# A change to a kernel

A Trainium2 kernel in raw Bass for eight cores. Each change is traced through the code before it is run; then its result is given, and at the end why.

## The inputs

From the reference program:

~~~python
kernel_name = 'mk_early_fusion_d1_tok_img1024_r4_94bd29'
~~~

The reference program's inputs, by name, type and shape, before any split over the cores:

~~~text
x: float32 [32, 3, 96, 96]
txt: float32 [32, 32, 256]
L0_tok_W: float32 [256, 768]
L0_tok_b: float32 [256]
L0_tok_pos_embd: float32 [1, 36, 256]
L0_attn_Wqkv: float32 [768, 256]
L0_attn_Wg: float32 [16, 256]
L0_attn_bg: float32 [16]
L0_attn_Wb: float32 [16, 256]
L0_attn_bb: float32 [16]
L0_attn_Wout: float32 [256, 256]
L0_ffn_router_w: float32 [256, 8]
L0_ffn_w1: float32 [8, 256, 256]
L0_ffn_w2: float32 [8, 256, 256]
L0_ffn_shared_gate_up: float32 [256, 512]
L0_ffn_shared_down: float32 [256, 256]
L0_ffn_shared_gate_w: float32 [256, 1]
~~~

## The kernel

This version passes the check below. Parts that the changes do not touch are left out, as marked.

~~~python
from contextlib import ExitStack
import concourse.bass as bass
from concourse import mybir
F32 = mybir.dt.float32
I32 = mybir.dt.int32
U32 = mybir.dt.uint32
ALU = mybir.AluOpType
ACT = mybir.ActivationFunctionType
AX = mybir.AxisListType
P = 128
CORES = 8
B_ALL = 32
B = B_ALL // CORES
D = 256
KD = D // P
H, DH = 16, 16
# ... lines 17 to 19 left out
KP = PD // P
E = 8
# ... lines 22 to 24 left out
STEPS = (PATCHES, TXT)
TILES = len(STEPS)
TOK = tuple(B * s for s in STEPS)
TOK_MAX = max(TOK)
PARTS = tuple(-(-t // P) for t in TOK)
DIMS = DH // KD
SUB = tuple(t // n for t, n in zip(TOK, PARTS))
C = 4
HALVES = 2
ROWS = DH // HALVES
LANES = B * H
assert HALVES * LANES == P
QUAD = H * HALVES
QUADS = P // QUAD
TURNS = ROWS // QUADS
CHUNKS = tuple(s // C for s in STEPS)
CHUNK0 = (0, CHUNKS[0])
# ... lines 42 to 45 left out
KEYS_END, QUERIES_END = (NEWTON, NEWTON + ROOT_STEPS), (NEWTON + ROOT_STEPS,) * TILES
RSTD_BANK, GATE_BANK, PAIR_BANK, QK_BANK = (4, 6), (7, 7), (0, 0), (5, 7)
PAIRS_AT = (0, CHUNKS[0] * KK)
NORMS_AT = ((0, STEPS[0]), (2 * STEPS[0], 2 * STEPS[0] + STEPS[1]))
NORMS = 2 * sum(STEPS)
FIRST_NORMS = STEPS[0]
# ... lines 52 to 60 left out
PIECE = KP // PIECES
UNITS = E + 2
UP_BANKS = 3
SUMS_AT = (9,)
FIRST_DOWN = (4, 5, 0, 6, 1, 2, 3, 7, E)
DOWN_BEFORE = 6
EARLY = (2, 4)
LAST_UP = (0, 1, 2, 3, 4, E, E + 1, 5, 6, 7)
LAST_HIDDEN = tuple(u for u in LAST_UP if u <= E)
LAST_DOWN = (0, 1, 2, 3, 4, E, 5, 6, 7)
LAST_BANKS = (1, 2, 3, 4)
# ... lines 72 to 81 stand in the diff
def group_no(i, grp):
    return sum(len(g) for g in GROUPS[:i]) + grp
def cell_end(i, grp):
    a, b = GROUPS[i][grp]
    return min(b, a + CELL_MOST)
def largest_group(solves):
    return max(GROUPS[i][grp][1] - GROUPS[i][grp][0] for i, grp in solves)
def group_of(i, c):
    return next(n for n, (a, b) in enumerate(GROUPS[i]) if a <= c < b)
SUMS = (((0, 4), (4, 7)), ((0, 4),))
SUM_END = tuple(g[-1][1] for g in SUMS)
SUM0 = (0, len(SUMS[0]))
READS = 2
OLAST0 = (0, CHUNKS[0] - SUM_END[0])
WARM_PIECE, WARM_MEAN = (9, 2, 3), 2
WARM_OUT, WARM_TURN, WARM_NORM = 10, 3, 5
# ... lines 98 to 109 stand in the diff
    with ExitStack() as ctx:
        def sb(name, shape, dt=F32):
            return ctx.enter_context(nc.sbuf_tensor(name, shape, dt))
        def per_tile(name, shape_of, dt=F32):
            return [sb(f"{name}{i}", shape_of(i), dt) for i in range(TILES)]
        def sem(name):
            return ctx.enter_context(nc.semaphore(name))
        cst = sb("cst", [P, CONSTS])
        patch_room = sb("patch_room", [P, KP * (D + TOK[0])])
# ... lines 119 to 144 left out
        def heads(n, i, order="p (b k t) -> p b k t"):
            at = KD * (n * TOK[i] + (5 * TOK[0] if i else 0))
            return heads_room[:, at:at + KD * TOK[i]].rearrange(order, b=B, k=KD)
        q_s, k_s, q_sq, k_sq = ([heads(n, i) for i in range(TILES)] for n in range(4))
        v_s = [heads(4, i, "p (k b t) -> p k b t") for i in range(TILES)]
        kk_prod = per_tile("kk_prod", lambda i: [P, B, KD, CHUNKS[i], KK])
        qk_prod = per_tile("qk_prod", lambda i: [P, B, KD, CHUNKS[i], QK])
# ... lines 152 to 154 left out
        kin, qin = (per_tile(n, lambda i: [P, DH, STEPS[i]]) for n in ("kin", "qin"))
        vin = per_tile("vin", lambda i: [P, STEPS[i], ROWS])
        n2, inv, newt = (sb(n, [P, NORMS]) for n in ("n2", "inv", "newt"))
        bits = sb("bits", [P, FIRST_NORMS], I32)
        key_norms = [inv[:, NORMS_AT[i][0]:NORMS_AT[i][0] + STEPS[i]] for i in range(TILES)]
        query_norms = [inv[:, NORMS_AT[i][1]:NORMS_AT[i][1] + STEPS[i]] for i in range(TILES)]
        beta_v = per_tile("beta_v", lambda i: [P, STEPS[i]])
        gam = per_tile("gam", lambda i: [P, CHUNKS[i], C, C + 1])
        gi = per_tile("gi", lambda i: [P, CHUNKS[i], C, C])
        beta_i = per_tile("beta_i", lambda i: [P, CHUNKS[i], C])
        first_k, first_q = (per_tile(n, lambda i: [P, CHUNKS[i], C]) for n in ("first_k", "first_q"))
        bgi, gq = (per_tile(n, lambda i: [P, CHUNKS[i], C, C]) for n in ("bgi", "gq"))
        A = per_tile("A", lambda i: [P, CHUNKS[i], C, C])
        X = per_tile("X", lambda i: [P, CHUNKS[i], C, ROWS + DH])
        dve_room = sb("dve_room", [P, largest_group(DVE_SOLVES), C - 1, ROWS + DH])
        pool_room = sb("pool_room", [P, largest_group(POOL_SOLVES), C - 1, ROWS + DH])
        kend = per_tile("kend", lambda i: [P, CHUNKS[i], DH, C])
        qdec = per_tile("qdec", lambda i: [P, CHUNKS[i], DH, C])
        PQ = per_tile("PQ", lambda i: [P, CHUNKS[i], C, C])
        S = sb("S", [P, sum(CHUNKS), ROWS, DH])
        prod = sb("prod", [P, ROWS, C, DH + 1])
        W = per_tile("W", lambda i: [P, CHUNKS[i], ROWS, C])
        terms = sb("terms", [P, ROWS, DH, C + 1])
        read = sb("read", [P, max(CHUNKS), DH + C, ROWS, C])
        def read_slots(i, c):
            flat = read[:, c].rearrange("p x r k -> p (x r k)")
            if c < SUM_END[i]:
                return flat.rearrange("p (x r k) -> p x r k", r=ROWS, k=C)
            return flat.rearrange("p (r k x) -> p x r k", r=ROWS, k=C)
        o_lane = per_tile("o_lane", lambda i: [P, ROWS, STEPS[i]])
# ... lines 185 to 202 left out
        hs = [room[:, 0:(E + 1) * KD * TOK[i]].rearrange("p (e k t) -> p e k t", e=E + 1, k=KD)
              for i, room in enumerate((heads_room, patch_room))]
# ... lines 205 to 207 left out
        bank = [ctx.enter_context(nc.psum_tensor(f"bank{n}", [P, 512], F32)) for n in range(8)]
        VAR, RSTD, LOGITS = TOK_MAX, 256, 400
        def stats(phase, i):
            return bank[5 if (phase, i) == (0, 1) else 0]
        def kk_sums(i):
            return bank[PAIR_BANK[i]][:, PAIRS_AT[i]:PAIRS_AT[i] + CHUNKS[i] * KK]
        def qk_sums(i):
            return bank[QK_BANK[i]][:, 0:CHUNKS[i] * QK]
        def cell_operands(i, grp):
            a, b = GROUPS[i][grp][0], cell_end(i, grp)
# ... lines 218 to 223 stand in the diff
            a, b = LANE_DIMS[i][part]
            return bank[n][:, 0:KD * (b - a) * STEPS[i]].rearrange("p (k j t) -> p k j t", k=KD, j=b - a)
        def value_block(i):
            return bank[VALUE_BANK][:, 0:KD * QUADS * STEPS[i]].rearrange("p (k r t) -> p k r t", k=KD, r=QUADS)
        def by_batch(n, i):
            return bank[n][:, 0:KD * TOK[i]].rearrange("p (k b t) -> p k b t", k=KD, b=B)
        (ld_const, ld_wk, ld_wvg, ld_wq, ld_txt, ld_out, ld_router, ld_up, ld_down, ld_shared) = (
            sem(n) for n in ("ld_const", "ld_wk", "ld_wvg", "ld_wq", "ld_txt", "ld_out", "ld_router",
                             "ld_up", "ld_down", "ld_shared"))
        comb_stored, comb_in = sem("comb_stored"), sem("comb_in")
        ld_patch = [sem(f"ld_patch{n}") for n in range(PIECES)]
        ld_wpatch = [sem(f"ld_wpatch{n}") for n in range(PIECES)]
        out_stored = [sem(f"out_stored{i}") for i in range(TILES)]
        (pe_patch, pe_mean, pe_var, pe_rstd, pe_k, pe_q, pe_gate, pe_v, pe_klanes, pe_vlanes, pe_qlanes, pe_n2, pe_kk, pe_qk, pe_lane_rstd, pe_sums, pe_turned, pe_wout,
         pe_router, pe_up, pe_down, pe_last_down, pe_h1) = (
            sem(n) for n in ("pe_patch", "pe_mean", "pe_var", "pe_rstd", "pe_k", "pe_q", "pe_gate", "pe_v", "pe_klanes", "pe_vlanes",
                             "pe_qlanes", "pe_n2",
# ... lines 241 to 250 stand in the diff
                             "pool_xk", "pool_solve", "pool_X", "pool_kend", "pool_gq", "pool_qdec", "pool_read",
                             "pool_hw"))
        (dve_const, dve_h, dve_xc, dve_vare, dve_x2, dve_kkp, dve_n2, dve_z, dve_newton, dve_beta, dve_gi, dve_bgi,
         dve_first, dve_A, dve_xk, dve_solve, dve_X, dve_PQ, dve_prod, dve_w, dve_terms, dve_S, dve_o,
         dve_h1, dve_lg, dve_z9, dve_route, dve_comb, dve_hprod, dve_hw, dve_out, dve_scaled, dve_acc) = (
            sem(n) for n in ("dve_const", "dve_h", "dve_xc", "dve_vare", "dve_x2", "dve_kkp", "dve_n2", "dve_z",
                             "dve_newton", "dve_beta", "dve_gi", "dve_bgi", "dve_first", "dve_A", "dve_xk", "dve_solve",
                             "dve_X", "dve_PQ", "dve_prod", "dve_w", "dve_terms", "dve_S", "dve_o",
                             "dve_h1", "dve_lg", "dve_z9", "dve_route", "dve_comb", "dve_hprod", "dve_hw",
                             "dve_out", "dve_scaled", "dve_acc"))
# ... lines 261 to 267 stand in the diff
                eng.wait_ge(dve_first, i + 1)
                eng.tensor_tensor(X[i][:, a:b, :, ROWS:], kin[i].rearrange("p j (n c) -> p n c j", c=C)[:, a:b],
                                  first_k[i][:, a:b].unsqueeze(3).to_broadcast([P, b - a, C, DH]), ALU.mult)\
                   .then_inc(keys_done, 1)
            def product(s):
                left = C - 1 - s
                if s == 0:
# ... lines 275 to 285 stand in the diff
                eng.wait_ge(product_done, at * (C - 1) + s + 1)
                eng.tensor_tensor(X[i][:, a:b, s + 1:C], X[i][:, a:b, s + 1:C], room[:, 0:b - a, 0:left],
                                  ALU.subtract).then_inc(done, 1)
            return [keys] + [part for s in range(C - 1) for part in (lambda s=s: product(s), lambda s=s: subtract(s))]
        def key_products(eng, i, done):
            eng.wait_ge(act_k, i + 1)
            k = k_s[i].rearrange("p b k (n c) -> p (b k) n c", c=C)
            out = kk_prod[i][:].rearrange("p b k n s -> p (b k) n s")
            for c in range(1, C):
                at = c * (c - 1) // 2
                eng.tensor_tensor(out[:, :, :, at:at + c],
                                  k[:, :, :, c:c + 1].to_broadcast([P, B * KD, CHUNKS[i], c]), k[:, :, :, 0:c],
                                  ALU.mult).then_inc(done, 1)
        @block.sync
        def _(sp):
            for n in range(PIECES):
                at = slice(n * PIECE, (n + 1) * PIECE)
                sp.dma_start(xin[:, at], patches[:, at]).then_inc(ld_patch[n], 16)
# ... lines 304 to 306 left out
            sp.wait_ge(pe_qk, TILES)
# ... lines 308 to 315 left out
            sp.wait_ge(pe_v, TILES)
            sp.wait_ge(comb_stored, 16)
            sp.dma_start(wq_room[:, 0:(E + 1) * TOK[0]], comb_d.rearrange("t e -> (t e)").unsqueeze(0)
                         .to_broadcast([P, (E + 1) * TOK[0]])).then_inc(comb_in, 16)
            for i in range(TILES):
# ... lines 321 to 325 left out
            for i in range(TILES):
                sp.wait_ge(out_stored[i], 16)
        @block.tensor
        def _(pe):
            def matmuls(dst, pairs, done=None):
                for n, (l, r) in enumerate(pairs):
                    mm = pe.matmul(dst, l, r, start=(n == 0), stop=(n == len(pairs) - 1))
                if done is not None:
                    mm.then_inc(done, 1)
# ... lines 335 to 340 left out
            def attended_means(i):
                matmuls(bank[4][:, 0:TOK[i]],
# ... lines 343 to 351 left out
            def deviations(i):
                s = SUB[i]
                pe.wait_ge(pool_rstd, norm_no(1, i) + 1)
                for part in range(PARTS[i]):
                    matmuls(stats(1, i)[:, RSTD + part * s:RSTD + (part + 1) * s],
                            [(rstd[i][:, part:part + 1].to_broadcast([s, P]), ident[0:s, 0:s])],
                            pe_rstd if part == PARTS[i] - 1 else None)
# ... lines 359 to 361 left out
            def lane_deviations(i):
                t, s = STEPS[i], SUB[i]
                def of(col):
                    def pairs(b):
                        part, first = divmod(b * t, s)
                        return [(col[:, part:part + 1].to_broadcast([s, QUAD]), ident[0:s, first:first + t])]
# ... lines 368 to 374 left out
            def project(i, m, blk):
                t, first = TOK[i], m * D + blk * P
# ... lines 377 to 387 left out
            def gates(i):
# ... lines 389 to 393 left out
                for m in range(2):
                    first = 3 * D + m * QUAD
# ... lines 396 to 400 left out
            def key_lanes(i, part):
# ... lines 402 to 406 left out
                else:
                    pe.wait_ge(act_k, TILES)
                    pe.wait_ge(v_in, TILES)
                dims_by_lane(i, part, KEY_BANK, k_s[i], pe_klanes)
            def query_lanes(i, part):
                if i == 0 and part == 0:
                    pe.wait_ge(act_qsq, TILES)
                elif i == 0:
                    pe.wait_ge(act_ksq, TILES)
                else:
                    pe.wait_ge(act_q, TILES)
                    pe.wait_ge(q_in, 1)
                dims_by_lane(i, part, QUERY_BANK, q_s[i], pe_qlanes)
            def dims_by_lane(i, part, banks, of, done):
# ... lines 421 to 426 left out
                mm.then_inc(done, 1)
# ... lines 428 to 435 left out
            def key_products(i):
                pe.wait_ge((dve_kkp, pool_kkp)[i], C - 1)
                if i == 1:
                    pe.wait_ge(dve_A, C - 1)
# ... lines 440 to 443 left out
            def other_norms(i, m, done=None):
# ... lines 445 to 447 left out
                at = NORMS_AT[i][m] - FIRST_NORMS
                head_sums(bank[NORM_BANK[1]][:, at:at + STEPS[i]], lambda b, blk: (k_sq, q_sq)[m][i][:, b, blk], done)
            def query_products(i):
                pe.wait_ge(pool_qkp, (i + 1) * C)
                if i == 0:
                    pe.wait_ge(dve_vare, TILES)
                else:
                    pe.wait_ge(dve_z, TILES)
                head_sums(qk_sums(i), lambda b, blk: qk_prod[i][:, b, blk].rearrange("p n s -> p (n s)"), pe_qk)
            def output_sums(i, n):
                a, b = SUMS[i][n]
                pe.wait_ge(pool_read, READS * (CHUNK0[i] + b))
                if n:
                    pe.wait_ge(act_sums, SUM0[i] + n)
# ... lines 462 to 466 left out
            def heads_turned(i):
                pe.wait_ge(act_sums, SUM0[i] + len(SUMS[i]))
                pe.wait_ge(dve_o, OLAST0[i] + CHUNKS[i] - SUM_END[i])
                by_turn = bank[4][:, 0:TURNS * TOK[i]].rearrange("p (q b t) -> p q b t", q=TURNS, b=B)
# ... lines 471 to 476 left out
            def attention_out(i):
                t = TOK[i]
                pe.wait_ge(act_turned, i + 1)
                pe.wait_ge(act_centred, TURNS)
                for blk in range(KD):
                    matmuls(bank[7][:, blk * t:(blk + 1) * t],
                            [(wo[:, n, blk * P:(blk + 1) * P], o_heads[i][:, n]) for n in range(TURNS)],
                            pe_wout if blk == KD - 1 else None)
            def router(i):
# ... lines 486 to 491 left out
                for part in range(PARTS[i]):
                    at = LOGITS + part * 16
                    matmuls(bank[LOGITS_BANK[i]][0:s, at:at + E + 1],
# ... lines 495 to 508 left out
            def first_up(u):
                if u < UP_BANKS:
                    pe.wait_ge(dve_terms, CHUNKS[0])
                    pe.wait_ge((q_in, q_in, k_in)[u], LANES_DONE[1])
                else:
# ... lines 514 to 516 left out
                    else:
                        pe.wait_ge(act_hs, old + 1)
                if u < EARLY[0]:
                    pe.wait_ge(dve_xc, norm_no(1, 0) + 1)
                else:
                    pe.wait_ge(dve_x2, 1)
                up(0, u, bank[1 + u % UP_BANKS], xc[0] if u < EARLY[0] else x2[0])
            def down(n):
                e, t = FIRST_DOWN[n], TOK[0]
# ... lines 526 to 532 stand in the diff
                    pe.wait_ge(dve_hw, e - POOL_WEIGHTS + 1)
                for blk in range(KD):
                    cols = slice(blk * P, (blk + 1) * P)
                    for f in range(KD):
                        mm = pe.matmul(bank[5 + blk][:, 0:t], wd[:, e, f, cols] if e < E else wsd[:, f, cols],
                                       hs[0][:, e, f, :], start=(n == 0 and f == 0), stop=(n == E and f == KD - 1))
                if n == E:
                    mm.then_inc(pe_down, 1)
            def last_up(n):
                u = LAST_UP[n]
                if n < len(LAST_BANKS):
                    if LAST_BANKS[n] == 4:
                        pe.wait_ge(dve_h1, TILES)
                    if n == 0:
                        pe.wait_ge(act_hs, E + 1)
                        pe.wait_ge(dve_hprod, 1)
                else:
# ... lines 550 to 552 left out
                    elif old == E + 1:
                        pe.wait_ge(dve_hprod, TILES)
                    else:
                        pe.wait_ge(act_hs, E + 2 + LAST_HIDDEN.index(old))
                if u < EARLY[1]:
                    pe.wait_ge(dve_xc, norm_no(1, 1) + 1)
                else:
                    pe.wait_ge(dve_x2, TILES)
                up(1, u, bank[LAST_BANKS[n % len(LAST_BANKS)]], xc[1] if u < EARLY[1] else x2[1])
            def last_down(n):
# ... lines 563 to 567 left out
                if e == E:
                    pe.wait_ge(dve_hprod, TILES)
                else:
                    pe.wait_ge(act_hs, E + 2 + LAST_HIDDEN.index(e))
                matmuls(bank[5 + n % 2][0:TOK[1], 0:D],
                        [(hprod[1][:, f, :] if e == E else hs[1][:, e, f, :],
                          wd[:, e, f, :] if e < E else wsd[:, f, :]) for f in range(KD)], pe_last_down)
            def last_tokens_turned():
                for blk in range(KD):
                    tr = pe.transpose(bank[7][0:TOK[1], blk * P:(blk + 1) * P], h1[1][:, blk, :], ident)
                tr.then_inc(pe_h1, 1)
            def warm(n):
                for _ in range(n):
                    pe.matmul(bank[3][:, 0:P], mean_w[:], mean_w[:], start=True, stop=True)
# ... lines 582 to 675 left out
        def _(act):
            act.preload_act_table_set("silu_and_others")
            for n in range(PIECES):
                at = slice(n * PIECE, min((n + 1) * PIECE, KP - 1))
                act.dma_start(wp[:, at], w_patch[:, at]).then_inc(ld_wpatch[n], 16)
# ... lines 681 to 683 left out
            def squares(phase, i):
                n = norm_no(phase, i)
                act.wait_ge(dve_xc, n + 1)
                act.activation(sq[i][:], xc[i][:], ACT.Square).then_inc(act_sq, 1)
            def deviations(i):
                act.wait_ge(dve_x2, i + 1)
                act.activation(rstd_all[i][:], stats(1, i)[:, RSTD:RSTD + TOK[i]], ACT.Copy).then_inc(act_rstd, 1)
            def lane_deviations(i):
                t = STEPS[i]
                sums = bank[RSTD_BANK[i]]
                act.wait_ge(pe_lane_rstd, i + 1)
                act.activation(rstd_l[i][:], sums[:, 0:t], ACT.Copy).then_inc(act_lane_rstd, 1)
# ... lines 696 to 701 left out
            def projected(dst, at, i, ready, done):
                act.wait_ge(ready, i + 1)
                act.activation(dst[i].rearrange("p b k t -> p k b t"), by_batch(at, i), ACT.Copy).then_inc(done, 1)
# ... lines 705 to 712 left out
            def values(i):
                act.wait_ge(pe_v, i + 1)
                act.activation(v_s[i], by_batch(VALUE_BANK, i), ACT.Copy).then_inc(act_v, 1)
            def lanes(dst, i, part, banks, ready, done):
                act.wait_ge(ready, (i and LANES_DONE[i - 1]) + part + 1)
                by_dim = dst[i][:].rearrange("p (k j) t -> p k j t", k=KD)
                act.activation(by_dim[:, :, slice(*LANE_DIMS[i][part])], lane_block(banks[i][part], i, part), ACT.Copy)\
                   .then_inc(done, 1)
# ... lines 721 to 724 left out
            def value_lanes(i):
                act.wait_ge(pe_vlanes, i + 1)
                act.activation(vin[i][:].rearrange("p t (k r) -> p k r t", k=KD), value_block(i), ACT.Copy)\
                   .then_inc(v_in, 1)
            def gates(i):
# ... lines 730 to 735 left out
                act.activation(gate[i][:], gate_t[i][:], ACT.Copy, scale=0.5, bias=0.5).then_inc(act_gate, 1)
            def decay(i, c):
                g = CHUNK0[i] + c
                if g == sum(CHUNKS) - 1:
# ... lines 740 to 742 left out
                act.activation(terms[:, :, :, C], S[:, g], ACT.Copy, scale=gam[i][:, c, C - 1, 0:1])\
                   .then_inc(act_decay, 1)
            def negated_values(i, c):
                g = CHUNK0[i] + c
                grp = group_of(i, c)
                if (i, grp) in DVE_SOLVES:
                    act.wait_ge(dve_X, (DVE_SOLVES.index((i, grp)) + 1) * (C - 1))
                else:
                    act.wait_ge(pool_X, (POOL_SOLVES.index((i, grp)) + 1) * (C - 1))
                if g > 1:
                    act.wait_ge(dve_w, g)
                act.activation(prod[:, :, :, DH], X[i][:, c, :, 0:ROWS].rearrange("p c r -> p r c"), ACT.Copy,
                               scale=-1.0).then_inc(act_neg, 1)
            def cells(i, grp):
                a, b = GROUPS[i][grp][0], cell_end(i, grp)
                keys, ends = cell_operands(i, grp)
                if (i, grp) in DVE_SOLVES:
                    act.wait_ge(dve_X, (DVE_SOLVES.index((i, grp)) + 1) * (C - 1))
                else:
                    act.wait_ge(pool_X, (POOL_SOLVES.index((i, grp)) + 1) * (C - 1))
                act.wait_ge(pool_kend, group_no(i, grp) + 1)
                if grp or i:
# ... lines 765 to 771 stand in the diff
                a, b = SUMS[i][n]
                act.wait_ge(pe_sums, SUM0[i] + n + 1)
# ... lines 774 to 779 stand in the diff
                    act.activation(sq[n][:].rearrange("p k t -> p (k t)")[:, 0:D], wo[:, n], ACT.Copy, scale=1.0 / D,
                                   accum_out=wo_mean[:, n:n + 1]).then_inc(act_wmean, 1)
            def output_weights_centred():
                for n in range(TURNS):
                    act.wait_ge(act_wmean, TURNS)
                    act.activation(wo[:, n], wo[:, n], ACT.Identity, scale=-1.0, bias=wo_mean[:, n:n + 1])\
                       .then_inc(act_centred, 1)
            def heads_turned(i):
                act.wait_ge(pe_turned, i + 1)
                act.activation(o_heads[i][:], bank[4][:, 0:TURNS * TOK[i]].rearrange("p (q t) -> p q t", q=TURNS),
                               ACT.Copy).then_inc(act_turned, 1)
            def hidden(e):
                if e < EARLY[0]:
                    act.wait_ge(dve_scaled, e + 1)
                    src = hs[0][:, e]
                else:
                    act.wait_ge(pe_up, e + 1)
                    src = blocks(1 + e % UP_BANKS, 0)
                act.activation(hs[0][:, e], src, ACT.Silu).then_inc(act_hs, 1)
            def last_hidden(e):
                n = LAST_UP.index(e)
# ... lines 801 to 806 left out
                act.activation(hs[1][:, e], src, ACT.Silu).then_inc(act_hs, 1)
            def last_tokens_turned():
                act.wait_ge(pe_h1, 1)
                act.activation(out_s[1][:], bank[7][0:TOK[1], 0:D], ACT.Copy).then_inc(act_h1, 1)
            def route_tanh(i):
                act.wait_ge(dve_z9, 2 * (i + 1))
                act.activation(t9[i][:], z9[i][:], ACT.Tanh, scale=0.5).then_inc(act_t9, 1)
            squares(0, 0)
            squares(0, 1)
# ... lines 816 to 826 left out
            cells(0, 0)
# ... lines 828 to 831 left out
            for c in range(CHUNKS[0]):
                if c:
                    negated_values(0, c)
                    decay(0, c)
                if c == 1:
                    act.preload_act_table_set("sqrt_and_others")
                    roots()
                    act.preload_act_table_set("silu_and_others")
                for _ in range(LANES_PLAN[c]):
                    late.pop(0)()
# ... lines 842 to 866 stand in the diff
            for e in LAST_HIDDEN[:5]:
                last_hidden(e)
            route_tanh(1)
            last_tokens_turned()
            for e in LAST_HIDDEN[5:]:
                last_hidden(e)
        @block.gpsimd
        def _(pool):
            pool.memset(minus_half[:], -0.5).then_inc(pool_const, 1)
            for i in range(TILES):
# ... lines 877 to 884 left out
            def query_products(i):
# ... lines 886 to 889 left out
                for c in range(C):
                    at = c * (c + 1) // 2
                    pool.tensor_tensor(out[:, :, :, at:at + c + 1],
                                       q[:, :, :, c:c + 1].to_broadcast([P, B * KD, CHUNKS[i], c + 1]),
                                       k[:, :, :, 0:c + 1], ALU.mult).then_inc(pool_qkp, 1)
            def by_chunk(ap):
                return ap.rearrange("p j (n c) -> p n c j", c=C)
            def wide(ap, width):
                return ap.unsqueeze(3).to_broadcast([*ap.shape, width])
            def by_dim(ap):
                return ap.rearrange("p j (n c) -> p n j c", c=C)
            def over_dims(ap):
                return ap.unsqueeze(2).to_broadcast([P, ap.shape[1], DH, C])
            def decays(i):
                n = CHUNKS[i]
# ... lines 905 to 910 left out
                for c in range(1, C):
                    pool.wait_ge(pool_gam, i * C + c)
                    pool.tensor_tensor(gam[i][:, :, c, 0:c + 1], gam[i][:, :, c - 1, 0:c + 1],
                                       alpha[:, :, c:c + 1].to_broadcast([P, n, c + 1]), ALU.mult).then_inc(pool_gam, 1)
            def value_weights(i):
                pool.wait_ge(act_gate, i + 1)
                pool.tensor_tensor(beta_v[i][:], gate[i][:, 1], rstd_l[i][:], ALU.mult).then_inc(pool_beta, 1)
            def values(i, grp):
                a, b = GROUPS[i][grp]
                pool.wait_ge(v_in, i + 1)
                pool.wait_ge(pool_beta, i + 1)
                pool.tensor_tensor(X[i][:, a:b, :, 0:ROWS], vin[i][:].rearrange("p (n c) r -> p n c r", c=C)[:, a:b],
                                   wide(beta_v[i][:].rearrange("p (n c) -> p n c", c=C)[:, a:b], ROWS), ALU.mult)\
                    .then_inc(pool_xv, 1)
            def last_keys(i, grp):
# ... lines 926 to 928 left out
                pool.tensor_tensor(kend[i][:, a:b], by_dim(kin[i])[:, a:b], over_dims(gi[i][:, a:b, C - 1]), ALU.mult).then_inc(pool_kend, 1)
            def query_decays(i):
                inv_q = query_norms[i].rearrange("p (n c) -> p n c", c=C)
                pool.wait_ge(dve_newton, QUERIES_END[i])
                pool.tensor_tensor(first_q[i][:], gam[i][:, :, :, 0], inv_q, ALU.mult).then_inc(pool_gq, 1)
                pool.wait_ge(dve_gi, i + 1)
                pool.tensor_tensor(gq[i][:], gi[i][:], wide(inv_q, C), ALU.mult).then_inc(pool_gq, 1)
            def queries(i, grp):
# ... lines 937 to 939 left out
                pool.tensor_tensor(qdec[i][:, a:b], by_dim(qin[i])[:, a:b], over_dims(first_q[i][:, a:b]), ALU.mult).then_inc(pool_qdec, 1)
            def read_out(i, c):
# ... lines 942 to 948 left out
                if g == 0:
                    pool.memset(read_slots(0, 0)[:, 0:DH], 0.0).then_inc(pool_read, 1)
                else:
# ... lines 952 to 954 left out
                    shape = [P, DH, ROWS, C]
                    pool.tensor_tensor(read_slots(i, c)[:, 0:DH],
                                       S[:, g].rearrange("p r j -> p j r").unsqueeze(3).to_broadcast(shape),
                                       qdec[i][:, c].unsqueeze(2).to_broadcast(shape), ALU.mult).then_inc(pool_read, 1)
# ... lines 959 to 961 left out
                shape = [P, C, ROWS, C]
                pool.tensor_tensor(read_slots(i, c)[:, DH:DH + C],
                                   W[i][:, c].rearrange("p r s -> p s r").unsqueeze(3).to_broadcast(shape),
                                   PQ[i][:, c].unsqueeze(2).to_broadcast(shape), ALU.mult).then_inc(pool_read, 1)
            def weighted(e):
                pool.wait_ge(act_hs, e + 1)
                pool.wait_ge(comb_in, 16)
                pool.tensor_tensor(hs[0][:, e], hs[0][:, e], cb[:, e].unsqueeze(1).to_broadcast([P, KD, TOK[0]]),
                                   ALU.mult).then_inc(pool_hw, 1)
# ... lines 971 to 1001 left out
            todo = prepare + [lambda e=e: weighted(e) for e in range(POOL_WEIGHTS)]
# ... lines 1003 to 1010 left out
        def _(dve):
# ... lines 1012 to 1016 left out
            dve.tensor_copy(dims_of[:].rearrange("p j (h g) -> p j h g", g=HALVES),
                            ident.rearrange("p (h j) -> p j h", j=DIMS).unsqueeze(3)
                            .to_broadcast([P, DIMS, H, HALVES])).then_inc(dve_const, 1)
# ... lines 1020 to 1045 left out
            def gate_logits(i):
# ... lines 1047 to 1049 left out
                dve.tensor_tensor(gate_z[i][:], bank[GATE_BANK[i]][:, 0:2 * t].rearrange("p (m t) -> p m t", m=2),
                                  rstd_l[i][:].unsqueeze(1).to_broadcast([P, 2, t]), ALU.mult).then_inc(dve_z, 1)
            def guarded(turn):
                width = (FIRST_NORMS, NORMS - FIRST_NORMS)[turn]
                at = turn * FIRST_NORMS
# ... lines 1055 to 1062 left out
            def first_inverse_norms():
                squares, guess, half_step = (ap[:, 0:FIRST_NORMS] for ap in (n2, inv, newt))
                def step(k, run):
                    def part():
                        if k:
                            dve.wait_ge(dve_newton, k)
                        else:
                            dve.wait_ge(dve_n2, 1)
                        run().then_inc(dve_newton, 1)
# ... lines 1072 to 1076 left out
            def other_inverse_norms():
                squares, guess, half_step = (ap[:, FIRST_NORMS:NORMS] for ap in (n2, inv, newt))
                def step(k, run):
                    def part():
                        if k == 0:
                            dve.wait_ge(dve_n2, 2)
                        elif k == 1:
                            dve.wait_ge(act_root, 1)
                        else:
                            dve.wait_ge(dve_newton, NEWTON + k)
                        run().then_inc(dve_newton, 1)
# ... lines 1088 to 1092 left out
            def couplings(i):
# ... lines 1094 to 1096 left out
                def betas():
                    dve.wait_ge(dve_newton, KEYS_END[i])
                    dve.wait_ge(act_gate, i + 1)
                    dve.tensor_tensor(beta_i[i][:], gate[i][:, 1].rearrange("p (n c) -> p n c", c=C), inv_k,
                                      ALU.mult).then_inc(dve_beta, 1)
                def decays():
                    dve.wait_ge(pool_gam, (i + 1) * C)
                    dve.tensor_tensor(gi[i][:], gam[i][:, :, :, 1:C + 1],
                                      inv_k.unsqueeze(2).to_broadcast([P, n, C, C]), ALU.mult).then_inc(dve_gi, 1)
                def first():
                    dve.wait_ge(dve_beta, i + 1)
                    dve.tensor_tensor(first_k[i][:], gam[i][:, :, :, 0], beta_i[i][:], ALU.mult).then_inc(dve_first, 1)
                def weighted_decays():
                    dve.wait_ge(dve_gi, i + 1)
                    dve.tensor_tensor(bgi[i][:], gi[i][:], beta_i[i][:].unsqueeze(3).to_broadcast([P, n, C, C]),
                                      ALU.mult).then_inc(dve_bgi, 1)
                def with_products():
                    dve.wait_ge(dve_bgi, i + 1)
                    dve.wait_ge(pe_kk, i + 1)
                    for c in range(1, C):
                        at = c * (c - 1) // 2
                        dve.tensor_tensor(A[i][:, :, c, 0:c], kk[:, :, at:at + c], bgi[i][:, :, c, 0:c], ALU.mult)\
                           .then_inc(dve_A, 1)
                return [betas, decays, first, weighted_decays, with_products]
            def query_couplings(i):
                qk = qk_sums(i).rearrange("p (n s) -> p n s", s=QK)
                def couple(c):
                    at = c * (c + 1) // 2
# ... lines 1125 to 1128 left out
                    dve.tensor_tensor(PQ[i][:, :, 0:c + 1, c], qk[:, :, at:at + c + 1], gq[i][:, :, c, 0:c + 1],
                                      ALU.mult).then_inc(dve_PQ, 1)
# ... lines 1131 to 1135 left out
            def chunk(i, c, fill):
                g = CHUNK0[i] + c
                shape = [P, ROWS, C, DH]
                grp = group_of(i, c)
                first = c == GROUPS[i][grp][0]
                if g:
                    dve.wait_ge(dve_S, g + 1)
                if first and (i, grp) in DVE_SOLVES:
                    dve.wait_ge(dve_X, (DVE_SOLVES.index((i, grp)) + 1) * (C - 1))
                elif first:
                    dve.wait_ge(pool_X, (POOL_SOLVES.index((i, grp)) + 1) * (C - 1))
# ... lines 1147 to 1176 left out
                shape = [P, ROWS, DH, C]
                dve.tensor_tensor(terms[:, :, :, 0:C], W[i][:, c].unsqueeze(2).to_broadcast(shape),
                                  ends.unsqueeze(1).to_broadcast(shape), ALU.mult)\
                   .then_inc(dve_terms, 1)
                fill()
                dve.wait_ge(dve_terms, g + 1)
                if g:
                    dve.wait_ge(act_decay, g)
# ... lines 1185 to 1196 left out
            def routing(i):
                s, n, r = SUB[i], PARTS[i], sum(ROUTE[:i])
                shape = [s, n, E]
# ... lines 1200 to 1202 left out
                    def part():
                        dve.wait_ge(dve_route, r + 2 * n + after)
                        run().then_inc(dve_route, 1)
                    return part
                def logits():
                    dve.wait_ge(pe_router, i + 1)
                    dve.tensor_copy(lg[i][:], bank[LOGITS_BANK[i]][0:s, LOGITS:LOGITS + 16 * n].rearrange("p (h e) -> p h e", h=n)
                                    [:, :, 0:E + 1]).then_inc(dve_lg, 1)
                def largest(part):
                    dve.wait_ge(dve_lg, i + 1)
# ... lines 1213 to 1222 left out
                def denominators():
                    dve.wait_ge(act_t9, i + 1)
                    dve.tensor_scalar(den[i][:], t, -1.0, 1.0, ALU.mult, ALU.add).then_inc(dve_route, 1)
                def weights():
                    dve.wait_ge(dve_route, r + ROUTE[i])
                    dve.tensor_tensor(comb[i][:, :, 0:E], chosen[i][:], rsum[i][:].unsqueeze(2).to_broadcast(shape),
                                      ALU.mult).then_inc(dve_comb, 1)
                return [
# ... lines 1231 to 1244 left out
                    step(7, lambda: dve.tensor_tensor(chosen[i][:], ex[i][:], mask[i][:], ALU.mult)),
# ... lines 1246 to 1248 left out
            def shared_product(i):
                if i == 0:
                    count, src = UNITS, bank[1 + (E + 1) % UP_BANKS]
                    dve.wait_ge(act_hs, E + 1)
                else:
                    n = LAST_UP.index(E + 1)
                    count, src = UNITS + n + 1, bank[LAST_BANKS[n % len(LAST_BANKS)]]
                    dve.wait_ge(act_hs, E + 2 + LAST_HIDDEN.index(E))
                dve.wait_ge(pe_up, count)
                dve.tensor_tensor(hprod[i][:], src[:, 0:KD * TOK[i]].rearrange("p (k t) -> p k t", k=KD), hs[i][:, E],
                                  ALU.mult).then_inc(dve_hprod, 1)
            def weighted(e):
                if e == E:
                    dve.wait_ge(dve_hprod, 1)
                else:
                    dve.wait_ge(act_hs, e + 1)
                dve.wait_ge(comb_in, 16)
                dve.tensor_tensor(hs[0][:, e], hprod[0][:] if e == E else hs[0][:, e],
                                  cb[:, e].unsqueeze(1).to_broadcast([P, KD, TOK[0]]), ALU.mult).then_inc(dve_hw, 1)
            def final():
                t = TOK[0]
                dve.wait_ge(pe_down, 1)
                for blk in range(KD):
                    ins = dve.tensor_tensor(out_s[0][:, blk], bank[5 + blk][:, 0:t], h1[0][:, blk], ALU.add)
                ins.then_inc(dve_out, 1)
            def scaled(i, e):
                if i == 0:
                    count, at = e + 1, 1 + e % UP_BANKS
                    if e == 0:
                        dve.wait_ge(pe_qlanes, LANES_DONE[1])
                else:
                    n = LAST_UP.index(e)
                    count, at = UNITS + n + 1, LAST_BANKS[n % len(LAST_BANKS)]
                dve.wait_ge(pe_up, count)
                dve.wait_ge(act_rstd, i + 1)
                dve.tensor_tensor(hs[i][:, e], blocks(at, i),
                                  rstd_all[i][:].unsqueeze(1).to_broadcast([P, KD, TOK[i]]), ALU.mult)\
                   .then_inc(dve_scaled, 1)
            def added(n):
                e = LAST_DOWN[n]
                dve.wait_ge(pe_last_down, n + 1)
                if n == 0:
                    dve.wait_ge(act_h1, 1)
                    dve.wait_ge(dve_comb, TILES)
                else:
                    dve.wait_ge(dve_acc, n)
                dve.scalar_tensor_tensor(out_s[1][:], bank[5 + n % 2][0:TOK[1], 0:D], comb[1][:, 0, e:e + 1],
                                         out_s[1][:], ALU.mult, ALU.add).then_inc(dve_acc, 1)
            patch_tokens()
            centred(0)
            centred(1)
# ... lines 1300 to 1306 stand in the diff
            for part in keys_norms[:2] + [lambda: variance(0, 1)] + keys_norms[2:] + couplings(0):
                part()
            for n, part in enumerate(solving(0, 0)):
                part()
                if n == 2:
                    gate_logits(1)
            gaps = [[[[] for _ in range(5)] for _ in range(CHUNKS[i])] for i in range(TILES)]
            def spread(parts, places):
                for part, (i, c, gap) in zip(parts, places, strict=True):
                    gaps[i][c][gap].append(part)
            def free(i, first, gaps_of=range(5)):
                return [(i, c, gap) for c in range(first, CHUNKS[i]) for gap in gaps_of]
            gaps[0][1][0].append(lambda: guarded(1))
            spread(other_norms, [(0, 1, 0)] + [(0, 1, 4)] * 3)
            spread(solving(0, 1), [(0, 1, 1), (0, 1, 1), (0, 1, 3), (0, 1, 3), (0, 1, 4), (0, 2, 0), (0, 2, 1)])
            spread(query_couplings(0), [(0, 2, 4)] * C)
            parts = couplings(1) + solving(1, 0)
            spread(parts, free(0, FILL_FROM)[:len(parts)])
            spread(query_couplings(1), [(0, 7, 1), (0, 7, 2), (0, 7, 3), (0, 7, 4)])
# ... lines 1326 to 1333 stand in the diff
                gaps[1][at][gap].append(lambda c=c: outputs(1, c))
            for i in range(TILES):
                for c in range(CHUNKS[i]):
                    turn = iter(gaps[i][c])
                    def fill():
                        for part in next(turn):
                            part()
                    chunk(i, c, fill)
            for c in range(SUM_END[1] + len(OUTPUTS_AT), CHUNKS[1]):
                outputs(1, c)
            for e in range(POOL_WEIGHTS + len(WEIGHTS_AT), E):
# ... lines 1345 to 1359 left out
def kernel(x, txt, L0_tok_W, L0_tok_b, L0_tok_pos_embd, L0_attn_Wqkv, L0_attn_Wg, L0_attn_bg, L0_attn_Wb, L0_attn_bb,
# ... lines 1361 to 1367 left out
    def blocked(w):
        return a(w).reshape(-1, P, w.shape[-1]).transpose(1, 0, 2)
# ... lines 1370 to 1381 left out
    by_row = w_v.reshape(H, HALVES, ROWS, D).transpose(2, 0, 1, 3).reshape(D, D)
# ... lines 1383 to 1410 left out
~~~

## The check

Each version is built for the chip and then run in the instruction-level simulator with its race detector on. The run must end, and the outputs must be finite and agree with the reference within bounds. A version can fail by a data race, a semaphore race, a deadlock, NaN or inf, wrong values, a read of memory that it has not written, or a refusal by the build. The simulator fills memory that was never written with NaN and refuses most reads of bytes that still belong to an earlier tile.

## Change 1, to the kernel above

~~~diff
--- before.py
+++ after.py
@@ -72,10 +72,10 @@
 GROUPS = (((0, 3), (3, 6), (6, 9)), ((0, 3), (3, 8)))
 DVE_SOLVES = ((0, 0), (0, 1), (1, 0))
 POOL_SOLVES = ((0, 2), (1, 1))
-CELL_BANK = {(0, 0): 6, (0, 1): 1, (0, 2): 2, (1, 0): 5, (1, 1): 6}
+CELL_BANK = {(0, 0): 6, (0, 1): 1, (0, 2): 2, (1, 0): 5, (1, 1): 7}
 CELL_GROUPS = tuple(CELL_BANK)
 CELL_MOST = 512 // (2 * C * DH)
-CELLS_AT = {(0, 2): (0, 1), (0, 5): (0, 2), (0, 8): (1, 0), (1, 2): (1, 1)}
+CELLS_AT = {(0, 2): (0, 1), (0, 5): (0, 2), (0, 8): (1, 0)}
 LANE_DIMS = (((0, 6), (6, DIMS)), ((0, DIMS),))
 LANES_DONE = tuple(sum(len(p) for p in LANE_DIMS[:i + 1]) for i in range(TILES))
 KEY_BANK, QUERY_BANK, VALUE_BANK = ((1, 2), (3,)), ((1, 2), (1,)), 3
@@ -98,12 +98,11 @@
 POOL_AHEAD = 1
 LANES_PLAN = (0, 3, 2, 0, 0, 0, 0, 0, 0)
 PREPARE_PLAN = (1, 3, 3, 2, 2, 2, 1, 0, 3)
-ACT_PLAN = (0, 1, 3, 4, 2, 1, 1, 0)
-POOL_PLAN = (5, 1, 0, 0, 0, 1, 0, 0)
+POOL_PLAN = (5, 1, 0, 0, 0, 1, 1, 0)
 FILL_FROM = 3
 POOL_CLEARED = 1 + 2 * TILES
 POOL_WEIGHTS = 4
-WEIGHTS_AT = ((6, 0), (6, 3), (6, 4))
+WEIGHTS_AT = ((5, 1), (5, 3), (5, 4))
 OUTPUTS_AT = {4: (6, 1)}
 def fused_block(nc, patches, txt, consts, w_patch, w_qkvg, w_out, w_router, w_up, w_down, w_shared_up,
                 w_shared_down, outs):
@@ -218,6 +217,12 @@
             at = (b - a) * C * DH
             keys, ends = (bank[CELL_BANK[i, grp]][:, n * at:(n + 1) * at] for n in range(2))
             return (keys.rearrange("p (n c j) -> p n c j", c=C, j=DH), ends.rearrange("p (n j c) -> p n j c", j=DH, c=C))
+        def bank_room(n, first):
+            chunks, left = largest_group(DVE_SOLVES), C - 1
+            flat = bank[n][:, first:first + chunks * left * (ROWS + DH)]
+            return flat.rearrange("p (n s x) -> p n s x", n=chunks, s=left)
+        solve_room = (dve_room, bank_room(4, 0), bank_room(0, 128))
+        pairs_kept = bank[0][:, 352:352 + CHUNKS[1] * C * C].rearrange("p (n c s) -> p n c s", c=C, s=C)
         def blocks(n, i):
             return bank[n][:, 0:KD * TOK[i]].rearrange("p (k t) -> p k t", k=KD)
         def lane_block(n, i, part):
@@ -241,10 +246,10 @@
                              "pe_kk", "pe_qk", "pe_lane_rstd", "pe_sums", "pe_turned", "pe_wout", "pe_router", "pe_up", "pe_down",
                              "pe_last_down", "pe_h1"))
         (act_sq, act_rstd, act_k, act_q, act_v, k_in, v_in, q_in, act_ksq, act_qsq, act_lane_rstd, act_guard, act_cells, act_root, act_tanh, act_gate, act_neg,
-         act_decay, act_sums, act_turned, act_t9, act_hs, act_h1, act_wmean, act_centred) = (
+         act_decay, act_sums, act_turned, act_t9, act_hs, act_h1, act_wmean, act_centred, act_pairs) = (
             sem(n) for n in ("act_sq", "act_rstd", "act_k", "act_q", "act_v", "k_in", "v_in", "q_in", "act_ksq", "act_qsq", "act_lane_rstd",
                              "act_guard", "act_cells", "act_root", "act_tanh", "act_gate", "act_neg", "act_decay", "act_sums", "act_turned", "act_t9",
-                             "act_hs", "act_h1", "act_wmean", "act_centred"))
+                             "act_hs", "act_h1", "act_wmean", "act_centred", "act_pairs"))
         (pool_const, pool_rstd, pool_kkp, pool_qkp, pool_gam, pool_beta, pool_xv, pool_xk, pool_solve, pool_X,
          pool_kend, pool_gq, pool_qdec, pool_read, pool_hw) = (
             sem(n) for n in ("pool_const", "pool_rstd", "pool_kkp", "pool_qkp", "pool_gam", "pool_beta", "pool_xv",
@@ -261,7 +266,7 @@
         block = ctx.enter_context(nc.Block())
         def norm_no(phase, i):
             return phase * TILES + i
-        def solves(eng, i, grp, at, keys_done, product_done, done, room):
+        def solves(eng, i, grp, at, keys_done, product_done, done, room, pairs=None):
             a, b = GROUPS[i][grp]
             def keys():
                 eng.wait_ge(k_in, LANES_DONE[i])
@@ -275,11 +280,13 @@
                     eng.wait_ge(dve_A, (i + 1) * (C - 1))
                     eng.wait_ge(keys_done, at + 1)
                     eng.wait_ge(pool_xv, group_no(i, grp) + 1)
+                    if pairs is not None:
+                        eng.wait_ge(act_pairs, 1)
                 if at or s:
                     eng.wait_ge(done, at * (C - 1) + s)
                 shape = [P, b - a, left, ROWS + DH]
                 eng.tensor_tensor(room[:, 0:b - a, 0:left], X[i][:, a:b, s:s + 1].to_broadcast(shape),
-                                  A[i][:, a:b, s + 1:C, s].unsqueeze(3).to_broadcast(shape), ALU.mult)\
+                                  (A[i] if pairs is None else pairs)[:, a:b, s + 1:C, s].unsqueeze(3).to_broadcast(shape), ALU.mult)\
                    .then_inc(product_done, 1)
             def subtract(s):
                 left = C - 1 - s
@@ -526,7 +533,7 @@
                 if n == 0:
                     pe.wait_ge(ld_down, 16)
                     pe.wait_ge(dve_PQ, TILES * C)
-                    pe.wait_ge(dve_terms, CHUNKS[0] + cell_end(1, 1))
+                    pe.wait_ge(dve_terms, CHUNKS[0] + cell_end(1, 0))
                 if e < POOL_WEIGHTS:
                     pe.wait_ge(pool_hw, e + 1)
                 else:
@@ -765,7 +772,7 @@
                     act.wait_ge(dve_PQ, (i + 1) * C)
                     act.wait_ge(q_in, LANES_DONE[1])
                 if (i, grp) == (1, 1):
-                    act.wait_ge(dve_terms, GROUPS[0][0][1])
+                    act.wait_ge(dve_lg, 1)
                 act.activation(ends, kend[i][:, a:b], ACT.Copy).then_inc(act_cells, 1)
                 act.activation(keys, X[i][:, a:b, :, ROWS:], ACT.Copy).then_inc(act_cells, 1)
             def sums(i, n):
@@ -774,6 +781,9 @@
                 act.activation(o_lane[i][:, :, a * C:b * C].rearrange("p r (n c) -> p n r c", c=C),
                                bank[4][:, 0:(b - a) * ROWS * C].rearrange("p (n r c) -> p n r c", r=ROWS, c=C),
                                ACT.Copy).then_inc(act_sums, 1)
+            def pairs():
+                act.wait_ge(dve_A, TILES * (C - 1))
+                act.activation(pairs_kept, A[1][:], ACT.Copy).then_inc(act_pairs, 1)
             def output_weight_means():
                 act.wait_ge(ld_out, 16)
                 for n in range(TURNS):
@@ -842,25 +852,26 @@
                 if (0, c) in CELLS_AT:
                     cells(*CELLS_AT[0, c])
                 if c == SUMS[0][0][1]:
+                    pairs()
                     output_weight_means()
                     output_weights_centred()
                 if c == SUMS[0][0][1] + 2:
                     sums(0, 0)
             sums(0, 1)
             heads_turned(0)
-            todo = [lambda: deviations(0), lambda: hidden(0), lambda: hidden(1),
-                    lambda: route_tanh(0), *(lambda e=e: hidden(e) for e in range(2, E + 1)), lambda: sums(1, 0)]
+            ahead = {1: [lambda: squares(1, 0)], 2: [lambda: hidden(0)]}
+            behind = {1: [lambda: deviations(0)],
+                      2: [lambda: route_tanh(0), lambda: hidden(1), lambda: hidden(2), lambda: cells(1, 1), lambda: hidden(3),
+                          lambda: hidden(4)],
+                      3: [lambda: hidden(5), lambda: hidden(6)], 4: [lambda: hidden(7), lambda: hidden(E)],
+                      5: [lambda: sums(1, 0)]}
             for c in range(CHUNKS[1]):
                 negated_values(1, c)
-                if c == 1:
-                    squares(1, 0)
+                for part in ahead.get(c, ()):
+                    part()
                 decay(1, c)
-                if (1, c) in CELLS_AT:
-                    cells(*CELLS_AT[1, c])
-                for _ in range(ACT_PLAN[c]):
-                    todo.pop(0)()
-            for part in todo:
-                part()
+                for part in behind.get(c, ()):
+                    part()
             heads_turned(1)
             squares(1, 1)
             deviations(1)
@@ -1300,7 +1311,8 @@
             variance(0, 0)
             key_products(dve, 0, dve_kkp)
             def solving(i, grp):
-                return solves(dve, i, grp, DVE_SOLVES.index((i, grp)), dve_xk, dve_solve, dve_X, dve_room)
+                at = DVE_SOLVES.index((i, grp))
+                return solves(dve, i, grp, at, dve_xk, dve_solve, dve_X, solve_room[at], pairs_kept if i else None)
             guarded(0)
             keys_norms, other_norms = first_inverse_norms(), other_inverse_norms()
             gate_logits(0)
@@ -1326,8 +1338,7 @@
             spread([lambda: outputs(0, 7), lambda: outputs(0, 8)], [(0, 8, 1), (0, 8, 2)])
             parts = ([lambda: attended(0), lambda: residual(0), lambda: variance(1, 0), lambda: normalised(0),
                       *(lambda e=e: scaled(0, e) for e in range(EARLY[0]))] + routing(0))
-            spread(parts, [(1, 0, 1), (1, 0, 3), (1, 0, 4), (1, 1, 1), (1, 1, 3), (1, 1, 4)]
-                   + ([(1, 2, 0)] * 3 + [(1, 2, 1)] * 4 + sorted(free(1, 2, range(2, 5)) * 2 + free(1, 3) * 3))[:len(parts) - 6])
+            spread(parts, [(1, 0, 1), (1, 0, 3), (1, 0, 4), (1, 1, 1), (1, 1, 3)] + [(1, 1, 4)] * 9 + [(1, 2, 0)] * (len(parts) - 14))
             spread([lambda e=e: weighted(e) for e in range(POOL_WEIGHTS, POOL_WEIGHTS + len(WEIGHTS_AT))],
                    [(1, *at) for at in WEIGHTS_AT])
             for c, (at, gap) in OUTPUTS_AT.items():
~~~

### Trace

1. Hunks in order.
 - `CELL_BANK[(1,1)]` goes 6→7, and `(1,2)` leaves `CELLS_AT`.
 - `ACT_PLAN` goes; `POOL_PLAN` and `WEIGHTS_AT` shift.
 - `bank_room`, `solve_room` and `pairs_kept` are new, in PSUM banks 4 and 0.
 - Semaphore `act_pairs` is added.
 - `solves` gains `pairs`, with a wait on `act_pairs`.
 - `down(0)` waits for `cell_end(1, 0)` instead of `cell_end(1, 1)`.
 - `cells(1,1)` waits for `dve_lg` instead of `dve_terms`.
 - ACT gains `pairs()`, called at c == 4, and a fixed schedule `ahead`/`behind` for tile 1.
 - `solving` picks a room per solve.
 - The tile 0 tail parts move earlier in DVE's gaps.

2. Sizes. `CHUNKS` is (9, 8), from the ends of `GROUPS`. `largest_group(DVE_SOLVES)` is 3, so a room is 3·3·24 = 216 columns. Bank 4 uses 0:216 and bank 0 uses 128:344. `pairs_kept` uses 352:352+128 = 480. All lie inside 512 fp32 columns and do not overlap. `kk_sums` holds 0:54 and 54:102 of bank 0.

3. Operands. The product writes PSUM from X in SBUF and A in SBUF, or `pairs` in PSUM: at most one PSUM tensor input. `subtract` reads X in SBUF and the room in PSUM. The Trainium skill's PSUM page allows VectorE one PSUM tensor input and 4-byte writes, so these are legal. `pairs()` is an fp32 ACT copy into PSUM, also legal. Pool keeps `pool_room`, which matters because Pool has no PSUM port.

4. Could bank 4 clash during solve (0,1)? DVE uses it in chunks (0,1) and (0,2). An earlier use is `RSTD_BANK[0]` = 4, read by ACT's `lane_deviations(0)`. DVE's `betas` waits for `act_gate`, and the gate depends on `rstd_l`. The next use is `output_sums(0, 0)`, which waits for `pool_read` 2·4 = 8, so for W of chunk 3. Chunk 3 opens group (0,1) and waits for `dve_X` 6, after the last subtract. For these two uses this bank closes on that chain.

5. Could bank 0 clash during solve (1,0)? The twelve parts of couplings(1) and solving(1,0) fill (0,3) gaps 0–4, (0,4) gaps 0–4 and (0,5) gaps 0–1. `with_products` is at (0,3,4), `keys` at (0,4,0), product 0 at (0,4,1). ACT writes `pairs_kept` only after `act.wait_ge(dve_A, TILES * (C - 1))`, that is 6, so DVE has finished reading both `kk_sums`. Product 0 waits for `act_pairs` 1; products 1 and 2 follow on the same queue. Phase 1 statistics for tile 0 need `attended(0)` at (1,0,1), later on DVE than the last subtract at (0,5,1). Ordered.

6. Does the new wait deadlock? ACT reaches `pairs()` after `negated_values(0, 4)`, which needs `dve_w` 4 and `dve_X` 6, and `decay(0, 4)`. The printed needs come from chunk 3 or earlier. DVE stops at (0,4,1) only until ACT gets there. No cycle appears.

7. Bank 7 for cells (1,1). `cells` waits for `dve_lg` 1, the copy of tile 0 logits. That follows the router, whose input needs `attended(0)`'s use of `attention_out(0)` in bank 7. `cell_end(1,1)` is min(8, 7) = 7, so 4 chunks fill 512 columns. `attention_out(1)` waits for `act_turned` 2, behind `heads_turned(1)`, which needs the last `dve_o`. `down(0)` uses banks 5 and 6; bank 5 holds cells (1,0), whose last reader is chunk (1,2): `dve_terms` 9+3 = 12. The weaker wait still fits, since bank 6 no longer holds (1,1).

8. ACT's tile 1 schedule.
 - c = 1: `squares(1, 0)`, the decay, then `deviations(0)` waiting for `dve_x2`; `scaled(0,0)` at (1,1,3) needs its result.
 - c = 2: `hidden(0)` before the decay needs `dve_scaled` 1, from (1,1,3), earlier than chunk (1,2). `route_tanh(0)` runs after `decay(1, 2)`, so routing at (1,2,0) can get `act_t9`.
 - `cells(1, 1)` stands after `hidden(2)`, which needs `pe_up` 3; PE's main order is left out.
 - Weights 4, 5, 6 at (1,5,·) need `act_hs` 5, 6, 7; by c = 3 ACT has issued `hidden(6)`.
 - c = 5: `sums(1, 0)` waits for PE, whose printed need is `pool_read` through chunk 3 of tile 1. The Pool and PE loops are left out, so a cycle there cannot be shown.

9. What does `pairs()` read? `act.activation(pairs_kept, A[1][:], ACT.Copy)` takes all of `A[1]`, [P, 8, 4, 4]. The printed writer is `dve.tensor_tensor(A[i][:, :, c, 0:c], ...)` for c = 1, 2, 3: elements (1,0); (2,0),(2,1); (3,0)–(3,2). That is 6 of 16 per chunk. Row 0, the diagonal and the upper triangle have no printed writer.

10. Is `A` cleared at the start? Before the change its printed reader takes `A[i][:, a:b, s + 1:C, s]`, strictly the lower triangle, so no clear was needed. The lines after `minus_half` are left out, but `POOL_CLEARED = 1 + 2 * TILES` leaves two counted clears per tile besides `minus_half`.
 - `PQ` needs one: `couple(c)` writes `PQ[i][:, :, 0:c + 1, c]` while `read_out` takes all of `PQ[i][:, c]`.
 - `gam` needs one: `decays` reads columns 1:C+1 whole.
 These two account for the constant. An uncounted clear of `A` in unseen lines cannot be excluded, but nothing printed wants one.

11. Does the unwritten part matter if the solve reads only the lower triangle of `pairs_kept`? The values would not reach an output. The copy itself, though, reads 10 unwritten elements per chunk and partition, which hold NaN. No wait can order a write that does not exist. The solve results would be finite, yet the read occurs on every schedule.

12. Weighing. The bank moves are covered by `act_pairs`, `dve_lg`, `dve_X` and the shortened `dve_terms` wait; the remaining scheduling doubts sit in unseen lines. The fault met first is the full copy of `A[1]`, of which only the strict lower triangle has a visible writer. The forecast is a refused read of unwritten memory at `pairs()`, with a hidden clear of `A` as the main way to pass.

Verdict before the run: it reads memory that it has not written, or goes out of bounds (chance of passing: 33 in 100).

### Result

The version read memory that it had not written, or went out of bounds.

~~~text
RuntimeError: Attempt to read data for sbuf tensor A1 (id: 77) accessed memory that's partially uninitialized
~~~

## Trying a fix

Step 9 already found it. The message's `A1` is `A[1]`, which `pairs()` copies whole, and "partially uninitialized" matches its 6 printed written elements of 16 per chunk. A repair must copy only `[c, 0:c]`; clearing `A[1]` would merely add work for elements that no product reads.

~~~diff
--- before.py
+++ after.py
@@ -282,5 +282,5 @@
                     eng.wait_ge(pool_xv, group_no(i, grp) + 1)
                     if pairs is not None:
-                        eng.wait_ge(act_pairs, 1)
+                        eng.wait_ge(act_pairs, C - 1)
                 if at or s:
                     eng.wait_ge(done, at * (C - 1) + s)
@@ -784,5 +784,6 @@
             def pairs():
                 act.wait_ge(dve_A, TILES * (C - 1))
-                act.activation(pairs_kept, A[1][:], ACT.Copy).then_inc(act_pairs, 1)
+                for c in range(1, C):
+                    act.activation(pairs_kept[:, :, c, 0:c], A[1][:, :, c, 0:c], ACT.Copy).then_inc(act_pairs, 1)
             def output_weight_means():
                 act.wait_ge(ld_out, 16)
~~~

The three copies read exactly the slices that `with_products` writes, behind `dve_A` 6, and supply every element that the products of solve (1,0) take. The new count is three increments of `act_pairs`, matched by the wait for `C - 1`; no space is added. The old error stopped the run early, so a bank conflict or a wait cycle in the moved tile 1 schedule may still show, though the printed chains speak against one. Chance of passing: 85 in 100.

The patched version passed the check.

The pass confirms the row copies, the count of 3 and the whole changed version together; the moved banks and schedule were tested by no run alone, and the patched version was not run on a chip. The patch cures the fault, since the unwritten elements are no longer read. It gives up the single copy for three. The try's "must" was too strong: a clear of `A[1]`, ordered before its writers, would also have filled the elements that the whole copy reads. The wait for `C - 1` adds no needless order: product 0 takes column 0 from all three rows.

## Why change 1 failed

Under this check a copy may take only elements that its source's writers have filled, and a wait such as `dve_A` 6 orders the writes that exist but supplies none for the rest. Before the change the products read `A[i][:, a:b, s + 1:C, s]`, strictly the lower triangle, and that range alone protected them.

Only the checker objects: the solve reads `pairs_kept` at `s + 1:C, s`, so the stale words would reach no result. No chip run of the failing version is reported.

The trace in hindsight. Steps 9 and 11 decided the case and hold: the first set the whole copy beside its partial writer, the second said that the values would reach no output. The result settles the doubt of step 10: no left-out line clears all of `A[1]` before the copy, as its reading of `POOL_CLEARED = 1 + 2 * TILES` suggested. Steps 7 and 8 leaned on left-out lines, such as the Pool and PE main loops. The patched version keeps those bank moves and that schedule, and the check found no fault there.

To carry over. When a change copies a whole tensor that earlier code read only in part, compare the copied range with the ranges its writers fill, as here with the strict lower triangle of `A`.
